# A change to a kernel

A Trainium2 kernel in Tile. Each change is traced through the code before it is run; then its result is given, and at the end why.

## The inputs

From the reference program:

~~~python
kernel_name = 'mk_conv_seq_d2_conv_nchw64_00641c'
def setup_inputs(seed: int = 0):
    np.random.seed(seed)
    _w = jnp.asarray
    def _rec_inputs():
        import jax
        import jax.numpy as jnp
        _gk = jax.random.key(seed)
        x = -0.0005207 + 1.001 * jax.random.normal(jax.random.fold_in(_gk, 1), (8, 64, 64, 64), jnp.float32)
        return x
    x = _rec_inputs()
    def _L0_conv_setup():
        import jax, jax.numpy as jnp
        import numpy as np
        B, C, H, W = (8, 64, 64, 64)
        C8 = C // 8
        key = jax.random.key(seed)
        ks = jax.random.split(key, 4)
        x = jax.random.normal(ks[0], (B, C, H, W), dtype=jnp.float32)
        Wf = jax.random.normal(ks[1], (C8, C), dtype=jnp.float32) * (1.0 / np.sqrt(C))
        Wg = jax.random.normal(ks[2], (C8, C), dtype=jnp.float32) * (1.0 / np.sqrt(C))
        Wh = jax.random.normal(ks[3], (C, C), dtype=jnp.float32) * (1.0 / np.sqrt(C))
        bf = jnp.zeros((C8,), dtype=jnp.float32)
        bg = jnp.zeros((C8,), dtype=jnp.float32)
        bh = jnp.zeros((C,), dtype=jnp.float32)
        return {'x': x, 'Wf': Wf, 'bf': bf, 'Wg': Wg, 'bg': bg, 'Wh': Wh, 'bh': bh}
    _L0_conv_all = _L0_conv_setup()
    _L0_conv_in = {k: v for k, v in _L0_conv_all.items() if k in ('Wf', 'bf', 'Wg', 'bg', 'Wh', 'bh', )}
    del _L0_conv_all
    def _L1_conv_setup():
        import jax, jax.numpy as jnp
        import numpy as np
        GROUPS = 8
        EPS = 1e-05
        def group_norm(x, gamma, beta):
            b, c, h, w = x.shape
            xg = x.reshape(b, GROUPS, c // GROUPS, h, w)
            mu = jnp.mean(xg, axis=(2, 3, 4), keepdims=True)
            var = jnp.mean((xg - mu) ** 2, axis=(2, 3, 4), keepdims=True)
            xn = ((xg - mu) * jax.lax.rsqrt(var + EPS)).reshape(b, c, h, w)
            return xn * gamma[None, :, None, None] + beta[None, :, None, None]
        key = jax.random.key(seed)
        ks = jax.random.split(key, 4)
        b, c, h, w = (4, 64, 64, 64)
        x = jax.random.normal(ks[0], (b, c, h, w), dtype=jnp.float32)
        gamma = jnp.ones((c,), dtype=jnp.float32)
        beta = jnp.zeros((c,), dtype=jnp.float32)
        w_qkv = jax.random.normal(ks[1], (3 * c, c), dtype=jnp.float32) * (1.0 / np.sqrt(c))
        b_qkv = jnp.zeros((3 * c,), dtype=jnp.float32)
        w_proj = jax.random.normal(ks[2], (c, c), dtype=jnp.float32) * (1.0 / np.sqrt(c))
        b_proj = jnp.zeros((c,), dtype=jnp.float32)
        return {'x': x, 'gamma': gamma, 'beta': beta, 'w_qkv': w_qkv, 'b_qkv': b_qkv, 'w_proj': w_proj, 'b_proj': b_proj}
    _L1_conv_all = _L1_conv_setup()
    _L1_conv_in = {k: v for k, v in _L1_conv_all.items() if k in ('gamma', 'beta', 'w_qkv', 'b_qkv', 'w_proj', 'b_proj', )}
    del _L1_conv_all
    return {
        "x": x,
        "L0_conv_Wf": _L0_conv_in["Wf"],
        "L0_conv_bf": _L0_conv_in["bf"],
        "L0_conv_Wg": _L0_conv_in["Wg"],
        "L0_conv_bg": _L0_conv_in["bg"],
        "L0_conv_Wh": _L0_conv_in["Wh"],
        "L0_conv_bh": _L0_conv_in["bh"],
        "L1_conv_gamma": _L1_conv_in["gamma"],
        "L1_conv_beta": _L1_conv_in["beta"],
        "L1_conv_w_qkv": _L1_conv_in["w_qkv"],
        "L1_conv_b_qkv": _L1_conv_in["b_qkv"],
        "L1_conv_w_proj": _L1_conv_in["w_proj"],
        "L1_conv_b_proj": _L1_conv_in["b_proj"],
    }
~~~

## The kernel

This version passes the check below. Parts that the changes do not touch are left out, as marked.

~~~python
from contextlib import ExitStack
import concourse.bass as bass
import concourse.tile as tile
from concourse import mybir
from concourse.bass import ds, ts
from concourse.masks import make_identity
from concourse._compat import with_exitstack
F32 = mybir.dt.float32
F32R = mybir.dt.float32r
I32 = mybir.dt.int32
AF = mybir.ActivationFunctionType
ALU = mybir.AluOpType
AX = mybir.AxisListType
PSUM = bass.MemoryType.PSUM
GROUPS = 8
EPS = 1e-5
CW = 512
P = 128
SUM_MIN = 1e-10
SUM_MAX = 1e18
def column(src):
    return src.rearrange("(c o) -> c o", o=1)
@with_exitstack
def kernel_body(
# ... lines 25 to 27 left out
    WfT: bass.AP,
    bf: bass.AP,
    WgT: bass.AP,
    bg: bass.AP,
    WhT: bass.AP,
    bh: bass.AP,
    gamma: bass.AP,
    beta: bass.AP,
    WqkvT: bass.AP,
    bqkv: bass.AP,
    WpT: bass.AP,
    bp: bass.AP,
    out: bass.AP,
):
    nc = tc.nc
    args = (x, WfT, bf, WgT, bg, WhT, bh, gamma, beta, WqkvT, bqkv, WpT, bp, out)
    flag = ctx.enter_context(tc.tile_pool(name="flag", bufs=1))
    n_bad = flag.tile([1, 1], I32, name="n_bad")
    fast_path(tc, n_bad, *args)
    reg = nc.values_load(n_bad[0:1, 0:1], min_val=0, max_val=P)
    with tc.If(reg > 0):
        general_path(tc, *args)
@with_exitstack
def fast_path(
    ctx, tc, n_bad, x, WfT, bf, WgT, bg, WhT, bh, gamma, beta, WqkvT, bqkv, WpT, bp, out
):
    nc = tc.nc
    B, C, N = x.shape
    C8 = WfT.shape[1]
    NH = N // 2
    NC = NH // CW
    NT = NH // P
    TPC = CW // P
    GS = C // GROUPS
    const = ctx.enter_context(tc.tile_pool(name="const", bufs=1))
    xpool = ctx.enter_context(tc.tile_pool(name="xpool", bufs=3))
    proj = ctx.enter_context(tc.tile_pool(name="proj", bufs=2))
    ppool = ctx.enter_context(tc.tile_pool(name="ppool", bufs=7))
    work = ctx.enter_context(tc.tile_pool(name="work", bufs=2))
    small = ctx.enter_context(tc.tile_pool(name="small", bufs=2))
# ... lines 68 to 73 stand in the diff
        for k in range(2):
            for h in range(2):
                nc.sync.dma_start(
                    t[ts(h, C), ts(k, NH // 2)], x[b, :, ds(h * NH + k * (NH // 2), NH // 2)]
                )
        x_tiles[b] = t
    def both(name, src):
        t = const.tile([P, 1], F32, name=name)
# ... lines 82 to 95 stand in the diff
    fgb = const.tile([P, 1], F32, name="fgb")
    for h in range(2):
        for i, (w, bias) in enumerate(((WfT, bf), (WgT, bg))):
            nc.scalar.dma_start(w1[ts(h, C), i, :], w)
            nc.gpsimd.dma_start(
                fgb[ts(2 * h + i, 4 * C8), :], bias.unsqueeze(0).broadcast_to([4, C8])
            )
    wfg = const.tile([P, 2, 4, C8], F32, name="wfg")
    nc.vector.tensor_copy(wfg, w1.unsqueeze(2).broadcast_to([P, 2, 4, C8]))
    wfg = wfg.rearrange("p i s c -> p (i s c)")
    lane, low = const.tile([P, 1], I32, name="lane"), const.tile([P, 1], I32, name="low")
    nc.gpsimd.iota(lane, pattern=[[0, 1]], base=0, channel_multiplier=1)
    nc.vector.tensor_scalar(
        low, lane, 1, 2 * C8, op0=ALU.logical_shift_right, op1=ALU.bitwise_and
    )
    nc.vector.tensor_tensor(low, low, lane, op=ALU.bitwise_and)
    nc.vector.tensor_single_scalar(low, low, 1, op=ALU.logical_shift_right)
    nc.vector.tensor_tensor(low, low, lane, op=ALU.bitwise_xor)
# ... lines 114 to 120 stand in the diff
    ones = const.tile([P, 32], F32, name="ones")
    nc.vector.memset(ones, 1.0)
    gavg = const.tile([P, 2, GROUPS, GS], F32, name="gavg")
    nc.gpsimd.memset(gavg, 0.5 / GS)
    for h in range(2):
        for half in range(2):
            rows = gavg[ts(half, C), h, :, :]
            nc.gpsimd.affine_select(
                out=rows, in_=rows, compare_op=ALU.is_ge, fill=0.0,
                base=0, pattern=[[-GS, GROUPS], [0, GS]], channel_multiplier=1,
            )
            nc.gpsimd.affine_select(
                out=rows, in_=rows, compare_op=ALU.is_ge, fill=0.0,
                base=GS - 1, pattern=[[GS, GROUPS], [0, GS]], channel_multiplier=-1,
            )
    gavg = gavg.rearrange("p h g s -> p (h g s)")
# ... lines 137 to 211 stand in the diff
                zs = work.tile([P, CW], F32, tag="zs", name=f"zs_{n}")
                nc.scalar.copy(zs, z[:, 0, :])
                for h in range(2):
                    for p in range(2):
                        row = 32 * (2 * h + p)
                        nc.sync.dma_start(zt[ts(h, C), p, :], zs[row : row + 1, :])
            def reciprocals():
                zh = small.tile([P, QP], F32, tag="zh", name=f"zh_{n}")
                nc.vector.tensor_add(zh, zt[:, 0, :], zt[:, 1, :])
                rt = stash[:, ts(index, QP)]
                nc.vector.reciprocal(rt, zh)
                dealt = recips[index]
                nc.sync.dma_start(dealt, rt)
                for h in range(2):
# ... lines 226 to 235 stand in the diff
        scale = 1.0
        banks = 1
        group = 3
        def before(self):
            def begin():
                fg = proj.tile([P, 3, NH], F32R, tag="parts", name=f"fg_{self.name}")
                self.f, self.g = fg[:, 0, :], fg[:, 1, :]
                self.vt = proj.tile([P, 2, NT, C], F32, tag="vt", name=f"vt_{self.name}")
                self.st = small.tile(
# ... lines 245 to 252 stand in the diff
            n = f"{self.name}_{k}"
            xt = x_tiles[self.b]
# ... lines 255 to 261 stand in the diff
            full = work.tile([P, 2, CW], F32, tag="full", bufs=1, name=f"full_{n}")
            nc.scalar.activation(full, ps, AF.Identity, bias=fgb)
            high = work.tile([P, 2, CW], F32R, tag="high", bufs=1, name=f"high_{n}")
            nc.vector.tensor_copy(high, full)
            split = work.tile([P, 2, CW], F32R, tag="split", bufs=1, name=f"split_{n}")
            nc.vector.scalar_tensor_tensor(
                split, high.bitcast(F32), lowmask, full, op0=ALU.mult, op1=ALU.add
            )
            for j in range(2):
                cols = ts(2 * k + j, CW)
                for h in range(2):
                    for p in range(2):
                        rows = ts(2 * h + p, 32)
                        for i, (dst, half) in enumerate(((self.f, h), (self.g, p))):
                            nc.sync.dma_start(
                                dst[rows, cols].bitcast(F32),
                                split[ts(2 * j + i, 32), half, :].bitcast(F32),
                            )
# ... lines 280 to 294 stand in the diff
            nc.vector.bn_stats(self.st[:, c, :], xc)
    class Layer1(Attention):
        kind = 1
        scale = C**-0.5
        banks = 2
        group = 2
        def __init__(self, b, st):
            super().__init__(b)
# ... lines 303 to 308 stand in the diff
            self.mu, self.a = mu, small.tile([P, 1], F32, tag="a", name=f"a_{n}")
            def channels():
# ... lines 311 to 324 stand in the diff
                nc.vector.tensor_single_scalar(
                    guess, ve.bitcast(I32), 1, op=ALU.logical_shift_right
                )
                nc.vector.tensor_scalar(
                    guess, guess, -1.0, float(0x5F3759DF), op0=ALU.mult, op1=ALU.add
                )
                y = guess.bitcast(F32)
                w = small.tile([P, 1], F32, tag="w", name=f"w_{n}")
                for i in range(4):
                    nc.vector.scalar_tensor_tensor(w, y, y, ve, op0=ALU.mult, op1=ALU.mult)
# ... lines 335 to 405 stand in the diff
    def run_until(s):
# ... lines 407 to 424 stand in the diff
        nonlocal acc, esum, first
        at, c = seq[i]
        t, p = divmod(j, 2)
        n = f"{at.name}_{c}"
        if j == 0:
            acc = [
                ps_a.tile([P, CW], F32, tag="a", name=f"acc_{n}_{m}") for m in range(at.banks)
            ]
            esum = work.tile([P, 2, 2, CW], F32, tag="esum", name=f"esum_{n}")
        at.weigh(acc, e[:, p], t, p, j == 0, j == 2 * NT - 1)
        if p == 0:
            return
        if t == 0:
            first = e
        else:
            nc.vector.tensor_add(esum, first if t == 1 else esum, e)
# ... lines 441 to 450 stand in the diff
            at_step(now + delay + 4, result)
    for i, (at, c) in enumerate(seq):
        j = 0
        while j < 2 * NT:
            blocks = range(j, min(j + at.group, 2 * NT))
            group = []
            for j in blocks:
                t, p = divmod(j, 2)
                ps = ps_s.tile([P, 2, CW], F32, tag="s", name=f"s_{at.name}_{c}_{j}")
                at.scores(ps, t, p, c)
                group.append((j, ps))
            new = []
            for j, ps in group:
                t, p = divmod(j, 2)
                if p == 0:
                    e = ppool.tile([P, 2, 2, CW], F32, tag="e", name=f"e_{at.name}_{c}_{t}")
                nc.scalar.activation(e[:, p], ps, AF.Exp, scale=at.scale)
                new.append((i, j, e))
            j = blocks[-1] + 1
            now = i * NT + j // 2 - 1
            run_until(now)
            for r in ready:
                weigh(*r, now)
            ready = new
    for r in ready:
        weigh(*r, len(seq) * NT)
    run_until((len(seq) + 2) * NT)
    ok = work.tile(list(stash.shape), F32, tag="zs", name="ok")
    nc.vector.tensor_scalar(ok, stash, 1.0 / SUM_MAX, None, op0=ALU.is_ge)
    nc.vector.scalar_tensor_tensor(ok, stash, 1.0 / SUM_MIN, ok, op0=ALU.is_le, op1=ALU.mult)
    least = small.tile([P, 1], F32, tag="least", name="least")
    nc.vector.tensor_reduce(least, ok, axis=AX.X, op=ALU.min)
# ... lines 483 to 489 stand in the diff
    ctx, tc, x, WfT, bf, WgT, bg, WhT, bh, gamma, beta, WqkvT, bqkv, WpT, bp, out
):
    nc = tc.nc
    B, C, N = x.shape
    C8 = WfT.shape[1]
    NT = N // P
    NC = N // CW
    GS = C // GROUPS
    NR = 4
    NH = N // 2
    const = ctx.enter_context(tc.tile_pool(name="g_const", bufs=1))
    xpool = ctx.enter_context(tc.tile_pool(name="g_xpool", bufs=1))
    ppool = ctx.enter_context(tc.tile_pool(name="g_ppool", bufs=3))
    work = ctx.enter_context(tc.tile_pool(name="g_work", bufs=2))
    small = ctx.enter_context(tc.tile_pool(name="g_small", bufs=2))
    ps_s = ctx.enter_context(tc.tile_pool(name="g_ps_s", bufs=3, space=PSUM))
    ps_a = ctx.enter_context(tc.tile_pool(name="g_ps_a", bufs=2, space=PSUM))
    wf = const.tile([C, P], F32, name="wf")
    wg = const.tile([C, P], F32, name="wg")
    fb = const.tile([P, 1], F32, name="fb")
    gb = const.tile([P, 1], F32, name="gb")
    for t in (wf, wg, fb, gb):
        nc.vector.memset(t, 0.0)
    for r in range(NR):
        nc.gpsimd.affine_select(
            out=gb, in_=gb, compare_op=ALU.not_equal, fill=1.0,
            base=-(32 * r + C8), pattern=[[0, 1]], channel_multiplier=1,
        )
    for r in range(NR):
        nc.sync.dma_start(wf[:, ds(32 * r, C8)], WfT)
        nc.sync.dma_start(wg[:, ds(32 * r, C8)], WgT)
        nc.sync.dma_start(fb[ds(32 * r, C8), :], column(bf))
        nc.sync.dma_start(gb[ds(32 * r, C8), :], column(bg))
    wh = const.tile([C, C], F32, name="wh")
    nc.sync.dma_start(wh, WhT)
    wq = const.tile([C, P], F32, name="wq")
    wk = const.tile([C, P], F32, name="wk")
    wv = const.tile([C, C], F32, name="wv")
    wp = const.tile([C, C], F32, name="wp")
    qb = const.tile([P, 1], F32, name="qb")
    kb = const.tile([P, 1], F32, name="kb")
    vb = const.tile([C, 1], F32, name="vb")
    pb = const.tile([C, 1], F32, name="pb")
    hb = const.tile([C, 1], F32, name="hb")
    gam = const.tile([C, 1], F32, name="gam")
    bet = const.tile([C, 1], F32, name="bet")
    for r in range(2):
        nc.sync.dma_start(wq[:, ts(r, C)], WqkvT[:, 0:C])
        nc.sync.dma_start(wk[:, ts(r, C)], WqkvT[:, C : 2 * C])
        nc.sync.dma_start(qb[ts(r, C), :], column(bqkv[0:C]))
        nc.sync.dma_start(kb[ts(r, C), :], column(bqkv[C : 2 * C]))
    nc.sync.dma_start(wv, WqkvT[:, 2 * C : 3 * C])
    nc.sync.dma_start(wp, WpT)
    nc.sync.dma_start(vb, column(bqkv[2 * C : 3 * C]))
    nc.sync.dma_start(pb, column(bp))
    nc.sync.dma_start(hb, column(bh))
    nc.sync.dma_start(gam, column(gamma))
    nc.sync.dma_start(bet, column(beta))
    ident = const.tile([P, P], F32, name="ident")
    make_identity(nc, ident)
    gavg = const.tile([C, GROUPS, GS], F32, name="gavg")
    nc.gpsimd.memset(gavg, 1.0 / GS)
    nc.gpsimd.affine_select(
        out=gavg, in_=gavg, compare_op=ALU.is_ge, fill=0.0,
        base=0, pattern=[[-GS, GROUPS], [0, GS]], channel_multiplier=1,
    )
    nc.gpsimd.affine_select(
        out=gavg, in_=gavg, compare_op=ALU.is_ge, fill=0.0,
        base=GS - 1, pattern=[[GS, GROUPS], [0, GS]], channel_multiplier=-1,
    )
    gavg = gavg.rearrange("p g s -> p (g s)")
    pbe = const.tile([C, 1], F32, name="pbe")
    t0 = ps_s.tile([P, 2, CW], F32, tag="s", name="pbe_ps")
    nc.tensor.matmul(t0[:C, 0, 0:1], wp, vb, start=True, stop=True)
    nc.vector.tensor_add(pbe, t0[:C, 0, 0:1], pb)
# ... lines 565 to 569 left out
    k_hi = const.tile([P, NH], F32, name="k_hi")
    nc.gpsimd.memset(k_sb[C : C + 1, :], 1.0)
    vts = []
    for i in range(2):
        t = const.tile([P, NT, P], F32, name=f"vt_{i}")
        nc.gpsimd.memset(t[:, :, C:P], 1.0)
        vts.append(t)
    def values_t(vt, src, w, c, name):
        ps = ps_s.tile([P, 2, CW], F32, tag="s", name=name)
        for t in range(CW // P):
            nc.tensor.matmul(ps[:, 0, ts(t, C)], src[:, ts(t, P)], w, start=True, stop=True)
        nc.vector.tensor_copy(
            vt[:, ds(c * (CW // P), CW // P), 0:C],
            ps[:, 0, 0 : (CW // P) * C].rearrange("p (t c) -> p t c", c=C),
        )
    def shift_rows(mx, rows, name):
        negm = small.tile([P, NT], F32, tag="negm", name=f"negm_{name}")
        nc.vector.tensor_reduce(negm, mx, axis=AX.X, op=ALU.max, negate=True)
        ps = ps_s.tile([P, 2, CW], F32, tag="s", name=f"negm_ps_{name}")
        nc.tensor.transpose(ps[:NT, 0, 0:P], negm, ident)
        row = small.tile([NT, P], F32, tag="negr", name=f"negr_{name}")
        nc.vector.tensor_copy(row, ps[:NT, 0, 0:P])
        for r in rows:
            nc.sync.dma_start(r.rearrange("o (t p) -> o t p", p=P), row)
    def normalised(acc, name):
        rden = work.tile([C, CW], F32, tag="rden", name=f"rden_{name}")
        nc.vector.reciprocal(rden, acc[C:P, :])
        o = work.tile([C, CW], F32, tag="o", name=f"o_{name}")
        nc.vector.tensor_mul(o, acc[0:C, :], rden)
        return o
    class Layer0:
        kind = 0
        scale = 1.0
        def __init__(self, xt, vt):
            self.x, self.vt, self.name = xt, vt, "g0"
            self.chunks = [0, 2, 4, 6, 1, 3, 5, 7]
            self.keys = [
                ((2 * h) * (NT // NR) + t, (2 * h + 1) * (NT // NR) + t)
                for t in range(NT // NR)
                for h in range(NR // 2)
            ]
        def before(self):
            self.mx = small.tile([P, NT, NC // 2], F32, tag="mx", name=f"mx_{self.name}")
            yield from (lambda c=c: self.project(c) for c in range(NC))
            yield from (
                lambda i=i, k=k: self.piece(i, k) for i in range(NT) for k in range(NC // 2)
            )
            rows = [f_sb[ds(32 * r + C8, 1), :] for r in range(NR)]
            yield lambda: shift_rows(self.mx, rows, self.name)
        def project(self, c):
            xc = self.x[:, ts(c, CW)]
            ps = ps_s.tile([P, 2, CW], F32, tag="s", name=f"fg_{self.name}_{c}")
            nc.tensor.matmul(ps[:, 0, :], wf, xc, start=True, stop=True)
            nc.tensor.matmul(ps[:, 1, :], wg, xc, start=True, stop=True)
            nc.scalar.activation(f_sb[:, ts(c, CW)], ps[:, 0, :], AF.Identity, bias=fb)
            r = c // 2
            nc.vector.tensor_scalar_add(
                g_sb[ts(r, 32), ts(c % 2, CW)], ps[ts(r, 32), 1, :], gb[ts(r, 32), :]
            )
            values_t(self.vt, xc, wh, c, f"h_{self.name}_{c}")
        def piece(self, i, k):
            ps = ps_s.tile([P, 2, CW], F32, tag="s", name=f"p1_{self.name}_{i}_{k}")
            for h in range(2):
                c = self.chunks[2 * k + h]
                rows = ds(32 * (c // 2), C8)
                nc.tensor.matmul(
                    ps[:, h, :], f_sb[rows, ts(i, P)], g_sb[rows, ts(c % 2, CW)],
# ... lines 637 to 639 left out
        def scores(self, ps_ap, j, ib):
            r, t = divmod(j, NT // NR)
            rows = ds(32 * r, C8 + 1)
            nc.tensor.matmul(
                ps_ap, g_sb[rows, ts(t, P)], f_sb[rows, ts(ib, CW)], start=True, stop=True
            )
        def finish(self, acc, ib):
            o = normalised(acc, f"{self.name}_{ib}")
            xc = self.x[:, ts(ib, CW)]
            nc.vector.scalar_tensor_tensor(xc, o, hb, xc, op0=ALU.add, op1=ALU.add)
            return None
    class Layer1:
        kind = 1
        scale = C**-0.5
        keys = [(2 * p, 2 * p + 1) for p in range(NT // 2)]
        def __init__(self, xt, vt, out):
            self.x, self.vt, self.out, self.name = xt, vt, out, "g1"
        def before(self):
            self.mx = small.tile([P, NT, NC // 2], F32, tag="mx", name=f"mx_{self.name}")
            yield self.statistics
            yield from (lambda c=c: self.project(c) for c in range(NC))
            yield from (
                lambda i=i, k=k: self.piece(i, k) for i in range(NT) for k in range(NC // 2)
            )
            yield lambda: shift_rows(self.mx, [q_sb[C : C + 1, :]], self.name)
        def statistics(self):
            n = self.name
            xt = self.x
            st = small.tile([C, NC, nc.vector.BN_STATS_DIM], F32, tag="st", name=f"st_{n}")
            for c in range(NC):
                nc.vector.bn_stats(st[:, c, :], xt[:, ts(c, CW)])
            mv = small.tile([C, nc.vector.BN_AGGR_DIM], F32, tag="mv", name=f"mv_{n}")
            nc.vector.bn_aggr(mv, st)
            ps = ps_s.tile([P, 2, CW], F32, tag="s", name=f"gn_{n}")
            nc.tensor.matmul(ps[:C, 0, 0:1], gavg, mv[:, 0:1], start=True, stop=True)
            self.mu = small.tile([C, 1], F32, tag="mu", name=f"mu_{n}")
            nc.vector.tensor_copy(self.mu, ps[:C, 0, 0:1])
            d = small.tile([C, 1], F32, tag="d", name=f"d_{n}")
            nc.vector.tensor_sub(d, mv[:, 0:1], self.mu)
            v = small.tile([C, 1], F32, tag="v", name=f"v_{n}")
            nc.vector.scalar_tensor_tensor(v, d, d, mv[:, 1:2], op0=ALU.mult, op1=ALU.add)
            nc.tensor.matmul(ps[:C, 1, 0:1], gavg, v, start=True, stop=True)
# ... lines 682 to 687 left out
            nc.vector.tensor_mul(self.a, rs, gam)
        def project(self, c):
            n = f"{self.name}_{c}"
            xn = work.tile([C, CW], F32, tag="xn", name=f"xn_{n}")
            nc.vector.tensor_scalar(
                xn, self.x[:, ts(c, CW)], self.mu, self.a,
                op0=ALU.subtract, op1=ALU.mult,
            )
            nc.vector.tensor_scalar_add(xn, xn, bet)
            ps = ps_s.tile([P, 2, CW], F32, tag="s", name=f"qk_{n}")
            nc.tensor.matmul(ps[:, 0, :], wq, xn, start=True, stop=True)
            nc.tensor.matmul(ps[:, 1, :], wk, xn, start=True, stop=True)
            nc.scalar.activation(
                q_sb[0:C, ts(c, CW)], ps[0:C, 0, :], AF.Identity, bias=qb[0:C, :]
            )
            nc.vector.tensor_scalar_add(q_hi[C:P, ts(c, CW)], ps[C:P, 0, :], qb[C:P, :])
            nc.scalar.activation(
                k_sb[0:C, ts(c, CW)], ps[0:C, 1, :], AF.Identity, bias=kb[0:C, :]
            )
            if c >= NC // 2:
                nc.vector.tensor_scalar_add(
                    k_hi[C:P, ts(c - NC // 2, CW)], ps[C:P, 1, :], kb[C:P, :]
                )
            values_t(self.vt, xn, wv, c, f"v_{n}")
        def piece(self, i, k):
            ps = ps_s.tile([P, 2, CW], F32, tag="s", name=f"p1_{self.name}_{i}_{k}")
# ... lines 714 to 724 left out
        def finish(self, acc, ib):
            o = normalised(acc, f"{self.name}_{ib}")
            def projection():
                n = f"{self.name}_{ib}"
                ps = ps_s.tile([P, 2, CW], F32, tag="s", name=f"pr_{n}")
                nc.tensor.matmul(ps[:C, 0, :], wp, o, start=True, stop=True)
                y = work.tile([C, CW], F32, tag="y", name=f"y_{n}")
                nc.vector.scalar_tensor_tensor(
                    y, ps[:C, 0, :], pbe, self.x[:, ts(ib, CW)],
                    op0=ALU.add, op1=ALU.add,
# ... lines 735 to 737 left out
    def pass_two(at):
        late = None
        ready = None
        acc = None
        def weigh(ib, p, e):
            nonlocal acc, late
            if p == 0:
                acc = ps_a.tile([P, CW], F32, tag="a", name=f"acc_{at.name}_{ib}")
            last = len(at.keys) - 1
            for h in range(2):
                nc.tensor.matmul(
                    acc, at.vt[:, at.keys[p][h], :], e[:, h, :],
                    start=(p == 0 and h == 0), stop=(p == last and h == 1),
                )
            if p == last:
                late = at.finish(acc, ib)
        for s in range(NC * len(at.keys)):
            ib, p = divmod(s, len(at.keys))
            ps = ps_s.tile([P, 2, CW], F32, tag="s", name=f"p2_{at.name}_{s}")
            for h in range(2):
                at.scores(ps[:, h, :], at.keys[p][h], ib)
            e = ppool.tile([P, 2, CW], F32, tag="e", name=f"e_{at.name}_{s}")
            nc.scalar.activation(e, ps, AF.Exp, scale=at.scale)
            if ready is not None:
                weigh(*ready)
            ready = (ib, p, e)
            if late is not None and p == 5:
# ... lines 765 to 767 left out
        if late is not None:
            late()
    with tc.For_i(0, B) as b:
        xt = xpool.tile([C, N], F32, tag="x", name="g_x")
        nc.sync.dma_start(xt, x[ds(b, 1), :, :].rearrange("o c n -> (o c) n"))
        for at in (
            Layer0(xt, vts[0]),
            Layer1(xt, vts[1], out[ds(b, 1), :, :].rearrange("o c n -> (o c) n")),
        ):
            for u in at.before():
                u()
            pass_two(at)
def kernel(**inputs):
# ... lines 781 to 787 left out
    laid = [
# ... lines 789 to 793 left out
        ("WhT", a["L0_conv_Wh"].T),
        ("bh", a["L0_conv_bh"]),
        ("gamma", a["L1_conv_gamma"]),
        ("beta", a["L1_conv_beta"]),
        ("WqkvT", a["L1_conv_w_qkv"].T),
        ("bqkv", a["L1_conv_b_qkv"]),
        ("WpT", a["L1_conv_w_proj"].T),
        ("bp", a["L1_conv_b_proj"]),
    ]
    nc = _bacc.Bacc("TRN2", target_bir_lowering=False, num_devices=1)
    arrays, args = {}, []
    for name, v in laid:
        v = _np.ascontiguousarray(v)
        arrays[f"in_{name}_dram"] = v
        args.append(
            nc.dram_tensor(
                f"in_{name}_dram", v.shape, _mybir.dt.from_np(v.dtype), kind="ExternalInput"
            ).ap()
        )
    args.append(
        nc.dram_tensor("out_0_dram", (b, c, h * w), F32, kind="ExternalOutput").ap()
    )
    with _tile.TileContext(nc) as tc:
        kernel_body(tc, *args)
    r = _run(nc, [arrays], core_ids=[0])
    return r.results[0]["out_0_dram"].reshape(b, c, h, w)
~~~

## The check

Each version is built for the chip and then run in the instruction-level simulator with its race detector on. The run must end, and the outputs must be finite and agree with the reference within bounds. A version can fail by a data race, a semaphore race, a deadlock, NaN or inf, wrong values, a read of memory that it has not written, or a refusal by the build. The simulator fills memory that was never written with NaN and refuses most reads of bytes that still belong to an earlier tile. Tile gives a tile its slot at its first write; tiles of one tag take their slots in the order in which the code first writes them, while other ready work may be reordered; a deadlock over slots is found when the kernel is built.

## Change 1, to the kernel above

~~~diff
--- before.py
+++ after.py
@@ -68,6 +68,19 @@
     dram = ctx.enter_context(tc.tile_pool(name="dram", bufs=1, space=bass.MemoryType.DRAM))
     ps_s = ctx.enter_context(tc.tile_pool(name="ps_s", bufs=3, space=PSUM))
     ps_a = ctx.enter_context(tc.tile_pool(name="ps_a", bufs=2, space=PSUM))
+    tensor_last = None
+    def in_order(made):
+        nonlocal tensor_last
+        if tensor_last is not None:
+            tc.add_manual_dep(
+                made.ins,
+                tensor_last.name,
+                mybir.DependencyInfo(mybir.DependencyClass.NoSync, mybir.DependencyReason.DATA),
+                reason="order",
+            )
+        tensor_last = made.ins
+    def matmul(*args, **kwargs):
+        in_order(nc.tensor.matmul(*args, **kwargs))
     x_tiles = {}
     def load_x(b):
         t = xpool.tile([P, NH], F32, tag="x", name=f"x_{b}")
@@ -82,14 +95,10 @@
         for h in range(2):
             nc.gpsimd.dma_start(t[ts(h, C), :], column(src))
         return t
-    def zeros(name, width=P):
-        t = const.tile([P, width], F32, name=name)
-        nc.vector.memset(t, 0.0)
-        return t
-    def diagonal(name, src):
-        t = zeros(name)
+    def twice(name, src):
+        t = const.tile([P, C], F32, name=name)
         for h in range(2):
-            nc.gpsimd.dma_start(t[ts(h, C), ts(h, C)], src)
+            nc.gpsimd.dma_start(t[ts(h, C), :], src)
         return t
     load_x(0)
     w1 = const.tile([P, 2, C8], F32, name="w1")
@@ -114,7 +123,7 @@
     nc.vector.tensor_single_scalar(low, low, C8, op=ALU.bitwise_and)
     lowmask = const.tile([P, 1], F32, name="lowmask")
     nc.vector.tensor_scalar(lowmask, low, -1.0 / C8, None, op0=ALU.mult)
-    wh = diagonal("wh", WhT)
+    wh = twice("wh", WhT)
     hb = both("hb", bh)
     ident = const.tile([P, P], F32, name="ident")
     make_identity(nc, ident)
@@ -137,75 +146,84 @@
     QP = 2 * CW // P
     stash = const.tile([P, 2 * B * NC * QP], F32, name="stash")
     recips = [dram.tile([P, QP], F32, name=f"recips_{i}") for i in range(2 * B * NC)]
+    k1 = {}
     def layer1_constants():
-        k1 = {}
-        def loads():
-            k1["wqk"] = wqk = const.tile([P, 2, C], F32, name="wqk")
-            for h in range(2):
+        wqk = const.tile([P, 2, C], F32, name="wqk")
+        for h in range(2):
+            nc.gpsimd.dma_start(
+                wqk[ts(h, C), :, :], WqkvT[:, 0 : 2 * C].rearrange("m (i c) -> m i c", i=2)
+            )
+        wp = twice("wp", WpT)
+        wv = const.tile([C, C], F32, name="wv")
+        nc.gpsimd.dma_start(wv, WqkvT[:, 2 * C : 3 * C])
+        qkb = const.tile([P, 2], F32, name="qkb")
+        for h in range(2):
+            for i in range(2):
                 nc.gpsimd.dma_start(
-                    wqk[ts(h, C), :, :], WqkvT[:, 0 : 2 * C].rearrange("m (i c) -> m i c", i=2)
-                )
-            k1["wp"] = diagonal("wp", WpT)
-            k1["wv"] = wv = const.tile([C, C], F32, name="wv")
-            nc.gpsimd.dma_start(wv, WqkvT[:, 2 * C : 3 * C])
-            for name, src in (
-                ("qb", bqkv[0:C]), ("kb", bqkv[C : 2 * C]), ("vb", bqkv[2 * C : 3 * C]),
-                ("pb", bp), ("gam", gamma), ("bet", beta),
-            ):
-                k1[name] = both(name, src)
+                    qkb[ts(h, C), i : i + 1], column(bqkv[ds(C if i != h else 0, C)])
+                )
+        vb = both("vb", bqkv[2 * C : 3 * C])
+        pb = both("pb", bp)
+        gam = both("gam", gamma)
+        bet = both("bet", beta)
+        wvt = const.tile([C, 2, C], F32, name="wvt")
+        wvp = const.tile([P, C], F32, name="wvp")
+        k1.update(wqk=wqk, qkb=qkb, gam=gam, pb=pb, wvp=wvp)
         def transposed():
             t0 = ps_s.tile([P, 2, CW], F32, tag="s", name="c_ps0")
-            nc.tensor.transpose(t0[:C, 0, 0:C], k1["wv"], ident[0:C, 0:C])
-            k1["wvt"] = wvt = const.tile([C, 2, C], F32, name="wvt")
+            in_order(nc.tensor.transpose(t0[:C, 0, 0:C], wv, ident[0:C, 0:C]))
             for h in range(2):
                 nc.vector.tensor_copy(wvt[:, h, :], t0[:C, 0, 0:C])
         def product():
             t1 = ps_s.tile([P, 2, CW], F32, tag="s", name="c_ps1")
-            nc.tensor.matmul(
-                t1[:, 0, 0:C], k1["wvt"].rearrange("m h c -> m (h c)"), k1["wp"][0:C, 0:C],
+            matmul(
+                t1[:, 0, 0:C], wvt.rearrange("m h c -> m (h c)"), wp[0:C, :],
                 start=True, stop=True,
             )
-            k1["wvp"] = wvp = zeros("wvp")
-            for h in range(2):
-                nc.vector.tensor_copy(wvp[ts(h, C), ts(h, C)], t1[ts(h, C), 0, 0:C])
+            nc.vector.tensor_copy(wvp, t1[:, 0, 0:C])
         def biases():
             t2 = ps_s.tile([P, 2, CW], F32, tag="s", name="c_ps2")
-            nc.tensor.matmul(t2[:, 0, 0:1], k1["wvp"], k1["bet"], start=True, stop=False)
-            nc.tensor.matmul(t2[:, 0, 0:1], k1["wp"], k1["vb"], start=False, stop=True)
-            for i, b, name in ((0, "qb", "qbe"), (1, "kb", "kbe")):
-                for h in range(2):
-                    nc.tensor.matmul(
-                        t2[ts(h, C), 1, i : i + 1], k1["wqk"][ts(h, C), i, :],
-                        k1["bet"][ts(h, C), :], start=True, stop=True,
+            for h in range(2):
+                rows = ts(h, C)
+                for i in range(2):
+                    matmul(
+                        t2[rows, h, i : i + 1], wqk[rows, i ^ h, :], bet[rows, :],
+                        start=True, stop=True,
                     )
-                k1[name] = const.tile([P, 1], F32, name=name)
-                nc.vector.tensor_add(k1[name], t2[:, 1, i : i + 1], k1[b])
-            k1["pbe"] = const.tile([P, 1], F32, name="pbe")
-            nc.vector.tensor_add(k1["pbe"], t2[:, 0, 0:1], k1["pb"])
-        return k1, loads, [transposed, product, biases]
+                matmul(t2[rows, h, 2:3], wvp[rows, :], bet[rows, :], start=True, stop=False)
+                matmul(t2[rows, h, 2:3], wp[rows, :], vb[rows, :], start=False, stop=True)
+            for h in range(2):
+                rows = ts(h, C)
+                nc.vector.tensor_add(qkb[rows, :], t2[rows, h, 0:2], qkb[rows, :])
+                nc.vector.tensor_add(pb[rows, :], t2[rows, h, 2:3], pb[rows, :])
+        return [transposed, product, biases]
     class Attention:
         def __init__(self, b):
             self.b, self.name = b, f"l{self.kind}_{b}"
         def values(self, src, w, c):
             ps = ps_s.tile([P, 2, CW], F32, tag="s", name=f"v_{self.name}_{c}")
             for t in range(TPC):
-                nc.tensor.matmul(ps[:, 0, ts(t, P)], src[:, ts(t, P)], w, start=True, stop=True)
+                for m in range(2):
+                    for h in range(2):
+                        matmul(
+                            ps[ts(m, C), h, ts(t, C)], src[ts(h, C), ds(t * P + m * C, C)],
+                            w[ts(h, C), :], start=True, stop=True,
+                        )
             nc.vector.tensor_copy(
                 self.vt[:, :, ts(c, TPC), :],
-                ps[:, 0, :].rearrange("k (t p c) -> k p t c", p=2, c=C),
+                ps[:, :, 0 : TPC * C].rearrange("k p (t c) -> k p t c", c=C),
             )
         def finish(self, acc, esum, c, index):
             n = f"{self.name}_{c}"
-            raw = work.tile([P, 2, CW], F32, tag="raw", bufs=3, name=f"raw_{n}")
-            for m, bank in enumerate(acc):
-                nc.scalar.copy(raw[:, m, :], bank)
+            raw = work.tile([P, CW], F32, tag="raw", bufs=3, name=f"raw_{n}")
+            self.total(raw, acc)
             zt = small.tile([P, 2, QP], F32, tag="zt", name=f"zt_{n}")
             r = work.tile([P, CW], F32, tag="r", name=f"r_{n}")
             def sums():
                 z = ps_s.tile([P, 2, CW], F32, tag="s", name=f"z_{n}")
                 for p in range(2):
                     for h in range(2):
-                        nc.tensor.matmul(
+                        matmul(
                             z[ts(2 * h + p, 32), 0, :], ones, esum[:, p, h, :],
                             start=True, stop=True, tile_position=(0, 32 * (2 * h + p)),
                         )
@@ -226,10 +244,8 @@
                     row = dealt[ts(h, C), :].rearrange("p e -> (p e)")
                     nc.sync.dma_start(r[ts(h, C), :], row.partition_broadcast(C))
             def result():
-                if len(acc) == 2:
-                    nc.vector.tensor_add(raw[:, 0, :], raw[:, 0, :], raw[:, 1, :])
-                nc.vector.tensor_mul(raw[:, 0, :], raw[:, 0, :], r)
-                self.residual(raw[:, 0, :], c)
+                nc.vector.tensor_mul(raw, raw, r)
+                self.residual(raw, c)
             return sums, reciprocals, result
     class Layer0(Attention):
         kind = 0
@@ -245,8 +261,8 @@
                     [P, NC, nc.vector.BN_STATS_DIM], F32, tag="st", name=f"st_{self.name}"
                 )
                 self.project(0)
-            return [(3, begin), (5, lambda: self.project(1))] + [
-                (7 + 2 * c, lambda c=c: self.values(x_tiles[self.b][:, ts(c, CW)], wh, c))
+            return [(20, begin), (28, lambda: self.project(1))] + [
+                (36 + 6 * c, lambda c=c: self.values(x_tiles[self.b][:, ts(c, CW)], wh, c))
                 for c in range(NC)
             ]
         def project(self, k):
@@ -255,7 +271,7 @@
             ps = ps_s.tile([P, 2, CW], F32, tag="s", name=f"fg_{n}")
             for j in range(2):
                 for h in range(2):
-                    nc.tensor.matmul(
+                    matmul(
                         ps[ts(j, C), h, :], wfg[ts(h, C), :], xt[ts(h, C), ts(2 * k + j, CW)],
                         start=True, stop=True,
                     )
@@ -280,15 +296,17 @@
         def scores(self, ps, t, p, c):
             for h in range(2):
                 rows = ts(2 * h + p, 32)
-                nc.tensor.matmul(
+                matmul(
                     ps[:, h, :], self.g[rows, ts(t, P)], self.f[rows, ts(c, CW)],
                     start=True, stop=True,
                 )
         def weigh(self, acc, e, t, p, start, stop):
             for h in range(2):
-                nc.tensor.matmul(
+                matmul(
                     acc[0][ts(h, C), :], self.vt[:, p, t, :], e[:, h, :], start=start, stop=stop
                 )
+        def total(self, raw, acc):
+            nc.scalar.copy(raw, acc[0])
         def residual(self, o, c):
             xc = x_tiles[self.b][:, ts(c, CW)]
             nc.vector.scalar_tensor_tensor(xc, o, hb, xc, op0=ALU.add, op1=ALU.add)
@@ -303,6 +321,7 @@
             self.st = st
         def before(self):
             n = self.name
+            xns = {}
             mv = small.tile([P, nc.vector.BN_AGGR_DIM], F32, tag="mv", name=f"mv_{n}")
             mu = small.tile([P, 1], F32, tag="mu", name=f"mu_{n}")
             v = small.tile([P, 1], F32, tag="v", name=f"v_{n}")
@@ -311,14 +330,14 @@
                 nc.vector.bn_aggr(mv, self.st())
             def means():
                 ps = ps_s.tile([P, 2, CW], F32, tag="s", name=f"gm_{n}")
-                nc.tensor.matmul(ps[:, 0, 0:1], gavg, mv[:, 0:1], start=True, stop=True)
+                matmul(ps[:, 0, 0:1], gavg, mv[:, 0:1], start=True, stop=True)
                 nc.vector.tensor_copy(mu, ps[:, 0, 0:1])
                 d = small.tile([P, 1], F32, tag="d", name=f"d_{n}")
                 nc.vector.tensor_sub(d, mv[:, 0:1], mu)
                 nc.vector.scalar_tensor_tensor(v, d, d, mv[:, 1:2], op0=ALU.mult, op1=ALU.add)
             def deviations():
                 ps = ps_s.tile([P, 2, CW], F32, tag="s", name=f"gv_{n}")
-                nc.tensor.matmul(ps[:, 0, 0:1], gavg, v, start=True, stop=True)
+                matmul(ps[:, 0, 0:1], gavg, v, start=True, stop=True)
                 ve = small.tile([P, 1], F32, tag="ve", name=f"ve_{n}")
                 nc.vector.tensor_scalar_add(ve, ps[:, 0, 0:1], EPS)
                 guess = small.tile([P, 1], I32, tag="guess", name=f"guess_{n}")
@@ -335,71 +354,81 @@
                     nc.vector.tensor_scalar(w, w, -0.5, 1.5, op0=ALU.mult, op1=ALU.add)
                     nc.vector.tensor_mul(y, y, w)
                 nc.vector.tensor_mul(self.a, y, k1["gam"])
+            def normal(c):
+                xns[c] = work.tile([P, CW], F32, tag="xn", name=f"xn_{n}_{c}")
+                nc.vector.tensor_scalar(
+                    xns[c], x_tiles[self.b][:, ts(c, CW)], mu, self.a,
+                    op0=ALU.subtract, op1=ALU.mult,
+                )
             def begin():
-                kq = proj.tile([P, 3, NH], F32, tag="parts", name=f"kq_{n}")
-                self.k, self.q = kq[:, 0:2, :], kq[:, 2, :]
+                self.parts = proj.tile([P, 3, NH], F32, tag="parts", name=f"kq_{n}")
                 self.vt = proj.tile([P, 2, NT, C], F32, tag="vt", name=f"vt_{n}")
-                self.project(0)
-            return [(0, channels), (2, means), (4, deviations), (6, begin)] + [
-                (6 + 2 * c, lambda c=c: self.project(c)) for c in range(1, NC)
-            ]
-        def project(self, c):
-            n = f"{self.name}_{c}"
-            xn = work.tile([P, CW], F32, tag="xn", name=f"xn_{n}")
-            nc.vector.tensor_scalar(
-                xn, x_tiles[self.b][:, ts(c, CW)], self.mu, self.a,
-                op0=ALU.subtract, op1=ALU.mult,
-            )
-            ps = ps_s.tile([P, 2, CW], F32, tag="s", name=f"qk_{n}")
+                self.project(0, xns[0])
+            early = self.b > 0
+            return (
+                [
+                    (s - (NC * NT if early else 0), u)
+                    for s, u in (
+                        ((46, channels), (48, means), (52, deviations))
+                        if early
+                        else ((16, channels), (18, means), (20, deviations))
+                    )
+                ]
+                + [(22 + 9 * c, lambda c=c: normal(c)) for c in range(NC)]
+                + [(25, begin)]
+                + [(25 + 9 * c, lambda c=c: self.project(c, xns[c])) for c in range(1, NC)]
+            )
+        def project(self, c, xn):
+            ps = ps_s.tile([P, 2, CW], F32, tag="s", name=f"qk_{self.name}_{c}")
             for i in range(2):
                 for h in range(2):
-                    nc.tensor.matmul(
-                        ps[ts(h if i == 0 else 1 - h, C), i, :], k1["wqk"][ts(h, C), i, :],
-                        xn[ts(h, C), :], start=True, stop=True,
+                    matmul(
+                        ps[ts(h ^ i, C), h, :], k1["wqk"][ts(h, C), i, :], xn[ts(h, C), :],
+                        start=True, stop=True,
                     )
             cols = ts(c, CW)
-            for p in range(2):
-                rows, others = ts(1 - p, C), ts(p, C)
+            for h in range(2):
                 nc.scalar.activation(
-                    self.k[rows, p, cols], ps[rows, 1, :], AF.Identity,
-                    bias=k1["kbe"][rows, :],
-                )
-                nc.sync.dma_start(self.k[others, p, cols], self.k[rows, p, cols])
-            nc.scalar.activation(
-                self.q[:, cols], ps[:, 0, :], AF.Identity, bias=k1["qbe"]
-            )
+                    self.parts[:, h, cols], ps[:, h, :], AF.Identity,
+                    bias=k1["qkb"][:, h : h + 1],
+                )
+                nc.sync.dma_start(
+                    self.parts[ts(h, C), 2, cols], self.parts[ts(1 - h, C), h, cols]
+                )
             self.values(xn, k1["wvp"], c)
         def scores(self, ps, t, p, c):
             for m in range(2):
                 for h in range(2):
-                    nc.tensor.matmul(
-                        ps[ts(m, C), h, :], self.k[ts(h, C), p, ds(t * P + m * C, C)],
-                        self.q[ts(h, C), ts(c, CW)], start=True, stop=True,
+                    matmul(
+                        ps[ts(m, C), h, :],
+                        self.parts[ts(h, C), 2 if p == h else 1 - h, ds(t * P + m * C, C)],
+                        self.parts[ts(h, C), h, ts(c, CW)], start=True, stop=True,
                     )
         def weigh(self, acc, e, t, p, start, stop):
             for m in range(2):
                 for h in range(2):
-                    nc.tensor.matmul(
+                    matmul(
                         acc[m][ts(h, C), :], self.vt[ts(m, C), p, t, :], e[ts(m, C), h, :],
                         start=start, stop=stop,
                     )
+        def total(self, raw, acc):
+            nc.vector.tensor_copy(raw, acc[0])
+            nc.vector.tensor_add(raw, acc[1], raw)
         def residual(self, o, c):
             nc.vector.scalar_tensor_tensor(
-                o, o, k1["pbe"], x_tiles[self.b][:, ts(c, CW)], op0=ALU.add, op1=ALU.add
+                o, o, k1["pb"], x_tiles[self.b][:, ts(c, CW)], op0=ALU.add, op1=ALU.add
             )
             for h in range(2):
                 nc.sync.dma_start(out[self.b, :, ds(h * NH + c * CW, CW)], o[ts(h, C), :])
             if c == NC - 1 and self.b + 3 < B:
                 load_x(self.b + 3)
-    lead = NC + 2
     layers0 = [Layer0(b) for b in range(B)]
     layers1 = [Layer1(b, lambda b=b: layers0[b].st) for b in range(B)]
-    chunks0 = [(at, c) for at in layers0 for c in range(NC)]
-    chunks1 = [(at, c) for at in layers1 for c in range(NC)]
-    seq = chunks0[:lead]
-    for i, one in enumerate(chunks1):
-        seq.append(one)
-        seq.extend(chunks0[lead + i : lead + i + 1])
+    order = [layers0[0]]
+    for b in range(1, B):
+        order += [layers0[b], layers1[b - 1]]
+    order.append(layers1[B - 1])
+    seq = [(at, c) for at in order for c in range(NC)]
     later = {}
     def at_step(s, work_):
         later.setdefault(s, []).append(work_)
@@ -407,18 +436,17 @@
         for k in sorted(k for k in later if k <= s):
             for u in later.pop(k):
                 u()
-    k1, loads, makes = layer1_constants()
     for _, u in layers0[0].before():
         u()
-    loads()
+    makes = layer1_constants()
     for b in (1, 2):
         load_x(b)
     for i, u in enumerate(makes):
-        at_step(NT + 4 + 2 * i, u)
-    for i, (at, c) in enumerate(seq):
-        if c == 0 and i > 0:
+        at_step(NT + 2 + 2 * i, u)
+    for i, at in enumerate(order):
+        if i > 0:
             for s, u in at.before():
-                at_step((i - 1) * NT + s, u)
+                at_step((i - 1) * NC * NT + s, u)
     ready = []
     acc = esum = first = None
     def weigh(i, j, e, now):
@@ -441,10 +469,10 @@
         if t == NT - 1:
             if at.kind == 1:
                 delay = 5
-            elif i + 2 < len(seq) and seq[i + 1][0].kind == 1 and seq[i + 2][0].kind == 0:
-                delay = NT + 2
+                if i + 2 < len(seq) and seq[i + 2][0].kind == 0 and c == NC - 2:
+                    delay = NT
             else:
-                delay = 8
+                delay = 7
             sums, reciprocals, result = at.finish(acc, esum, c, i)
             at_step(now + delay, sums)
             at_step(now + delay + 2, reciprocals)
@@ -483,7 +511,7 @@
     bad = small.tile([P, 1], F32, tag="bad", name="bad")
     nc.vector.tensor_scalar(bad, least, -1.0, 1.0, op0=ALU.mult, op1=ALU.add)
     ps = ps_s.tile([P, 2, CW], F32, tag="s", name="bad_ps")
-    nc.tensor.matmul(ps[0:1, 0, 0:1], bad, ones[:, 0:1], start=True, stop=True)
+    matmul(ps[0:1, 0, 0:1], bad, ones[:, 0:1], start=True, stop=True)
     nc.vector.tensor_copy(n_bad, ps[0:1, 0, 0:1])
 @with_exitstack
 def general_path(
~~~

### Trace

1. The hunks in order:
 - `in_order` and `matmul` chain every TensorE instruction of `fast_path` to the previous one.
 - `diagonal` and `zeros` go; `twice` gives [P, C] tiles (`wh`, `wp`).
 - `layer1_constants` now loads at once: `wqk`, `wp`, `wv`, `qkb` [P,2], `vb`, `pb`, `gam`, `bet`, `wvt`, `wvp`.
 - `biases` uses `t2[rows, h, ...]`; `qkb` and `pb` are updated in place.
 - `values` becomes 64x64 matmuls into `ps[ts(m, C), h, ts(t, C)]`.
 - `raw` shrinks to [P, CW]; `total` fills it.
 - Layer0 `before` steps move to 20, 28, 36+6c.
 - Layer1 keeps one `parts` tile, splits `normal` from `project`, and gets an `early` schedule.
 - `order` becomes layer by layer, and the offset in the at_step loop becomes `(i - 1) * NC * NT + s`. Delays become 5, NT and 7.

2. Sizes: B=8, C=64, NH=2048, NC=4, NT=16, TPC=4, QP=8. One layer is 64 steps, one chunk 16.

3. Can the TensorE chain close a cycle? The edge goes from each instruction to the one made earlier in the code, so it only enforces code order. A cycle then needs a slot whose last reader stands later in the code than the write that wants the slot. Each `ps_s` tile is read right after its matmuls: scores by `nc.scalar.activation(e[:, p], ps, ...)`, `z` by `nc.scalar.copy(zs, z[:, 0, :])`, the rest in the same function. Three scores tiles of two banks fill the pool and are freed by the exps before `run_until`. No cycle arises there.

4. PSUM banks: `ps_s` takes 3 x 2 and `ps_a` 2, 8 in all. Row tile and bank: in `values` row tile h writes bank h; in `project` `ps[ts(h ^ i, C), h, :]` does too; Layer1 `weigh` pairs row tile m with `acc[m]`; `biases` uses bank h. The Trainium skill says different row tiles must not write one bank and quadrant at once; none do. In `biases` the column-2 group has start, then accumulate, with no start between them in its bank and quadrants, so its bits survive.

5. Does the q/k layout hold? Plane 0 holds q of half 0 in the lower rows (h=0, i=0) and k of half 0 in the upper (h=0, i=1). Plane 1 holds k of half 1 below and q of half 1 above. Bias column h must match: `ds(C if i != h else 0, C)` gives column 0 q below and k above, column 1 k below and q above. The addition from `wqk[rows, i ^ h, :]` agrees. The DMA puts k of half h into plane 2 on rows h. `2 if p == h else 1 - h` then picks k of half p on rows h for every pair. It closes as correct.

6. Constants: `wvp` is copied for all 128 rows from `t1[:, 0, 0:C]`, whose stationary is two copies of `wvt`, so both halves are filled. `makes` runs at 18, 20, 22, and the first reader of `k1` is L1_0 at step 80 or later. It closes. `total` takes one PSUM operand per VectorE instruction, which is legal.

7. When do results land? The last weigh of chunk i comes with the first group of chunk i+1, at now = 16(i+1). For Layer0 the delay is 7, so `sums` is at 16(i+1)+7, `reciprocals` at +9 and `result` at +11. Layer0's `residual` does the update of x and then `nc.vector.bn_stats(self.st[:, c, :], xc)`. For L0_0 the results come at 27, 43, 59, 75.

8. Held work tiles: the longest is Layer1 chunk 2 with delay 16, whose result comes at T+20. Chunk 3 takes a second `raw` at T+16, and the next chunk takes one at T+32, so three are enough. `esum` of chunk 2 is read at T+16, and the L0 chunk 0 that wants its slot first writes at t=1, after that run_until. `zt` and `r` of chunk 2 are written at T+16 and T+18, those of chunk 3 at T+21 and T+23. `xn` is written at 22+9c and read at 25+9c, two slots. `parts` and `vt` are wanted at step 20 or later of the running layer, after the layer before it had its last weigh at step 0. All close.

9. Layer1 statistics, first case. `order` gives L0_0 index 0, L0_b index 2b-1, L1_{b-1} index 2b, and L1_7 index 15. L1_0, index 2, has `early` false: channels at 64+16=80, after 75. This closes.

10. Middle case, L1_3: index 8, `early` true, so channels is at 7*64+46-64 = 430. L0_3 has index 5, chunks 20 to 23, and its last result is at 384+11 = 395. 430 is later, so all four bn_stats precede. The subtraction of 64 lands the work in the layer at index i-2, which is L1_2.

11. Last case, L1_7. Is the layer at index i-2 still a Layer1? Index 15 minus 2 is 13, which is L0_7 itself, because `order.append(layers1[B - 1])` adds no Layer0 in front. `early = self.b > 0` is true for b=7. channels comes at 14*64-18 = 878, means at 880, deviations at 884. L0_7 has chunks 52 to 55, with last weighs at 848, 864, 880 and 896, and results at 859, 875, 891 and 907. At 878 only `st[:, 0, :]` and `st[:, 1, :]` have been written.

12. Does anything delay the read? `run_until` pops keys at or below s in sorted order, so 878 is popped before 891 and 907. `nc.vector.bn_aggr(mv, self.st())` reads the whole `st` tile of L0_7, which exists since its `begin` at 12*64+20 = 788. Tile tracks dependencies from accesses already made; writes that stand later in the code become write-after-read, so they wait for this read. No edge makes the read wait for chunks 2 and 3.

13. What is in those bytes? Tag "st" has 2 slots in `small`, and eight tiles pass through it. L0_7's tile takes its slot at the bn_stats of step 859; its predecessor in that slot is L0_5's. The bytes of chunks 2 and 3 therefore still belong to L0_5's tile, and the simulator refuses such a read. No NaN fill is met there, since those bytes were written before, and no wait is missing on a real edge, so neither a NaN nor a race comes first.

14. The rest of L1_7: `normal(0)` is at 896+22 = 918, after 907, so x itself is complete. Its `a` and `mu` slots are those of L1_5, while L1_6 uses the other until 881, so there is no slot cycle. xpool: `load_x(b+3)` is issued in L1_b's last result, after its last reading of x_b and before L0_{b+3}'s begin.

15. Weighing: layouts, banks and slots close. The one fault found is certain on every schedule: code order places `bn_aggr` for batch 7 ahead of two of its four `bn_stats`. The forecast is a build that succeeds and a refused read of `st` bytes that still hold the earlier tile. Wrong values would be the result only if that read were let through.

Verdict before the run: it reads memory that it has not written, or goes out of bounds (chance of passing: 4 in 100).

### Result

The version read memory that it had not written, or went out of bounds.

~~~text
RuntimeError: Attempt to read data for sbuf tensor st_l0_7_17120 (id: 1276) accessed memory that's potentially conflicting with
  - st_l0_5_11528 (line 260, id: 884)
~~~

## Trying a fix

Steps 11 to 13 found this fault: `st_l0_7_17120` is batch 7's statistics tile, and `st_l0_5_11528` is the earlier owner of its slot. The repair must place L1_7's `channels` after step 907; the unshifted branch of `early` does so and leaves the earlier layers' schedule alone.

~~~diff
--- before.py
+++ after.py
@@ -365,5 +365,5 @@
                 self.vt = proj.tile([P, 2, NT, C], F32, tag="vt", name=f"vt_{n}")
                 self.project(0, xns[0])
-            early = self.b > 0
+            early = 0 < self.b < B - 1
             return (
                 [
~~~

L1_7 now runs `channels`, `means` and `deviations` at 912, 914 and 916, after L0_7's last result at 907 and before `normal(0)` at 918. L1_6 makes its last `normal` at 881, so two slots of `mu` and `a` suffice. Each new `ps_s` tile is read in the function that writes it, and the TensorE queue order follows code order. The remaining risk is a fault late in the run or wrong values that the refused read hid; that weighs little. Chance of passing: 91 in 100.

The patched version passed the check.

The run confirms that placing `channels` at 912 for batch 7 ends the refused read and that no second fault shows; the patched version was not run on a chip. The patch cures the fault: `bn_aggr` now follows all four `bn_stats`. It gives up only the early statistics of the last batch. The same cure could be made in the step list, at any step after 907 that leaves `deviations` ahead of `normal(0)` at 918.

## Why change 1 failed

The checker's own rule decides: it refuses most reads of bytes that an earlier tile still owns, and this read by `bn_aggr` is one of them. Before the change, `lead = NC + 2` put L1_7's first chunk at index 60, so `channels` ran at 944, after L0_7's last result at 940. A chip would be harmed too (not run): nothing orders the two later `bn_stats` before the read, so batch 7 would be normalised with stale statistics.

The trace in hindsight. The forecast was right. Step 11 decided it, and its index and step numbers recount. Step 13 predicted the previous owner of the slot, which the message names.

One detail of step 1 is false: `layer1_constants` only makes the tiles `wvt` and `wvp`, and `transposed` and `product` fill them later, so they are not loaded at once; the forecast does not rest on it.

The result confirms that the build ends and that the refused read comes first. The patched version passed, which closes the doubts of steps 3 to 8 about the tensor chain, banks, plane layout and held slots for the simulator only. The remark of step 15 on wrong values, had the read been let through, was not run.

To carry over. When a schedule moves work earlier by a fixed offset that relies on alternating layers, compute the step for the first, a middle and the last batch, and compare each with the producer's final write, because the last batch may lack the layer that the offset assumes.
